# A change to a kernel

A Trainium2 kernel in raw Bass. Each change is traced through the code before it is run; then its result is given, and at the end why.

## The inputs

The reference program's inputs, by name, type and shape:

~~~text
L0_attn_X: float32 [2, 2048, 512]
L0_attn_ln_g: float32 [512]
L0_attn_ln_b: float32 [512]
L0_attn_Wq: float32 [512, 512]
L0_attn_bq: float32 [512]
L0_attn_Wk: float32 [512, 512]
L0_attn_bk: float32 [512]
L0_attn_Wv: float32 [512, 512]
L0_attn_bv: float32 [512]
L0_attn_Wo: float32 [512, 512]
L0_attn_bo: float32 [512]
L0_ffn_gate_up_packed: int32 [2816, 64]
L0_ffn_gate_up_scales: float16 [4, 2816]
L0_ffn_down_packed: int32 [512, 176]
L0_ffn_down_scales: float16 [11, 512]
~~~

## The kernel

This version passes the check below. Parts that the changes do not touch are left out, as marked.

~~~python
import concourse.bass as bass
import concourse.mybir as mybir
F32 = mybir.dt.float32
F32R = mybir.dt.float32r
F16 = mybir.dt.float16
BF16 = mybir.dt.bfloat16
I32 = mybir.dt.int32
U16 = mybir.dt.uint16
ALU = mybir.AluOpType
ACT = mybir.ActivationFunctionType
AX = mybir.AxisListType
B, S, D, H, DH = 2, 2048, 512, 16, 32
T = B * S
I = 1408
IC = I // 128
KC = D // 128
NT = T // 512
SC = float(1.0 / (32.0 ** 0.5))
NEG = -1.0e30
XS = 256.0
BASE = 16512
C0 = 7936
WD0 = C0 + 45056
A0 = C0 + 90112
X0 = A0 + 45056
H0 = X0 + 32768
XB0 = H0 + 20480
XR0 = XB0 + 8192
QS0 = A0
KP0 = C0 + 65536
LAG = 9
NE = 4
class Signal:
    def __init__(self, nc, name, step=1):
        self.sem, self.step, self.n, self.turn = nc.alloc_semaphore(name), step, 0, {}
    def up(self, key=None):
        self.n += self.step
        if key is not None:
            self.turn[key] = self.n
        return self.sem, self.step
    def at(self, key):
        return self.sem, self.turn.get(key, 0)
    def now(self):
        return self.sem, self.n
    def mark(self, key):
        self.turn[key] = self.n
class Ring:
    def __init__(self, banks):
        self.banks, self.took, self.place = banks, [], {}
    def take(self, key):
        if key not in self.place:
            self.place[key] = len(self.took)
            self.took.append(key)
        n = self.place[key]
        return self.banks[n % len(self.banks)], self.took[n - len(self.banks)] if n >= len(self.banks) else None
    def of(self, key):
        return self.banks[self.place[key] % len(self.banks)]
class Eng:
    def __init__(self, e):
        self.e, self.seen = e, {}
    def wait_ge(self, sem, value):
        if self.e is not None:
            assert value > 0, sem.name
            if self.seen.get(sem.name, 0) < value:
                self.seen[sem.name] = value
                self.e.wait_ge(sem, value)
    def then_inc(self, sem, value):
        return self
    def matmul(self, *a, **k):
        return self.e.matmul(*a, **k) if self.e else self
    def transpose(self, *a, **k):
        return self.e.transpose(*a, **k) if self.e else self
    def activation(self, *a, **k):
        return self.e.activation(*a, **k) if self.e else self
    def tensor_tensor(self, *a, **k):
        return self.e.tensor_tensor(*a, **k) if self.e else self
    def tensor_scalar(self, *a, **k):
        return self.e.tensor_scalar(*a, **k) if self.e else self
    def scalar_tensor_tensor(self, *a, **k):
        return self.e.scalar_tensor_tensor(*a, **k) if self.e else self
    def tensor_copy(self, *a, **k):
        return self.e.tensor_copy(*a, **k) if self.e else self
    def reduce_max(self, *a, **k):
        return self.e.reduce_max(*a, **k) if self.e else self
    def reciprocal(self, *a, **k):
        return self.e.reciprocal(*a, **k) if self.e else self
    def bn_stats(self, *a, **k):
        return self.e.bn_stats(*a, **k) if self.e else self
    def bn_aggr(self, *a, **k):
        return self.e.bn_aggr(*a, **k) if self.e else self
    def memset(self, *a, **k):
        return self.e.memset(*a, **k) if self.e else self
    def affine_select(self, *a, **k):
        return self.e.affine_select(*a, **k) if self.e else self
    def block_transpose(self, *a):
        return self.e.transpose(*a) if self.e else self
    def dma_start(self, *a, **k):
        return self.e.dma_start(*a, **k) if self.e else self
class Prog:
    def __init__(self, nc, a):
        self.nc, self.a, self.nuid = nc, a, 0
        self.xa = nc.dram_tensor("xa", [T, D], F32).ap()
        self.xc = nc.dram_tensor("xc", [T, D], F32).ap()
        self.dg = nc.dram_tensor("dg", [IC, 128, 1024], F16).ap()
        self.dd = nc.dram_tensor("dd", [IC, 128, 2 * D], F32).ap()
        self.dk = nc.dram_tensor("dk", [32, 4 * S], F16).ap()
        bank = [nc.alloc_psum_tensor(f"ps{i}", [128, 512], F32) for i in range(2)]
        pair = [nc.alloc_psum_tensor(f"pp{i}", [128, 2, 512], F32) for i in range(3)]
        self.b = [bank[0][:, :], bank[1][:, :]] + [pair[i][:, n, :] for i in range(3) for n in range(2)]
        self.signals = []
        self.constants()
# ... lines 112 to 118 left out
        self.out = Out(self)
    def at(self, shape, dt, off):
        self.nuid += 1
        return self.nc.alloc_sbuf_tensor_at(f"sb{self.nuid}", list(shape), dt, offset=BASE + off)
    def sign(self, name, step=1):
        s = Signal(self.nc, name, step)
        self.signals.append(s)
        return s
    def constants(self):
        o = 0
        def take(shape, dt, size):
            nonlocal o
            t = self.at(shape, dt, o)
            o += (size + 31) // 32 * 32
            return t
# ... lines 134 to 138 left out
        self.ones = take([128, 32], F32, 128)
# ... lines 140 to 146 left out
        self.bias = take([128, 4, 4], F32, 64)
        self.bvb = take([128, 512], F32, 2048)
        self.bob = take([128, 512], F32, 2048)
        self.sg = take([128, 22, 4], F32, 352)
        self.sd = take([128, 4, 11], F32, 176)
        self.junk = take([128, 512], BF16, 1024)
        assert o <= C0
    def ffn_memory(self):
        self.wg = self.at([128, IC, KC, 2, 128], F16, C0 + 22528)
        self.wd = self.at([128, IC, 2, D], F32R, WD0)
        self.x1 = [self.at([128, KC, 512], F16, X0 + 8192 * i) for i in range(2)]
        self.x2 = [self.at([128, KC, 512], F16, X0 + 8192 * i + 4096) for i in range(2)]
        self.acc = [[self.at([128, 512], F32, A0 + 6144 * u + 2048 * i) for i in range(3)] for u in range(2)]
        self.tmp = [self.at([128, 512], F32, A0 + 12288 + 2048 * i) for i in range(2)]
        self.ysb = [self.at([128, 512], F32, A0 + 16384 + 2048 * i) for i in range(4)]
        self.h1 = [self.at([128, 512], F32R, H0 + 2048 * i) for i in range(3)]
        self.h2 = [self.at([128, 512], F32R, H0 + 6144 + 2048 * i) for i in range(3)]
        self.sil = [self.at([128, 512], F32, H0 + 12288 + 2048 * i) for i in range(2)]
        self.h = [self.at([128, 512], F32, H0 + 16384 + 2048 * i) for i in range(2)]
        self.xb = [self.at([128, 512], F32, XB0 + 2048 * i) for i in range(4)]
        self.xr = [self.at([128, 512], F32, XR0 + 2048 * i) for i in range(4)]
        self.marks = self.at([32, 4, 512], F16, H0)
        self.rows = self.at([16, 128], F32, XR0 + 7168)
        o = X0 + 16384
        self.pk = self.at([128, IC, 192], I32, o)
        self.vv = self.at([128, 4, 768], U16, o + 8448)
        self.w32 = [self.at([128, 4, 128], F32, XR0 + 2048 * i) for i in range(2)]
        self.t1 = [self.at([128, 384], U16, XR0 + 4096 + 1536 * i) for i in range(2)]
        self.sc16 = self.at([11, 2816 + 512], F16, A0 + 24576 + 13312)
        self.sc32 = self.at([11, 2816 + 512], F32, A0 + 24576)
    def attention_memory(self):
        self.qs = self.at([128, 4, 2, S], F16, QS0)
        self.ks = self.at([128, 4, 2, S], F16, C0)
        self.v = self.at([128, 16, D], F32, C0 + 32768)
        o = QS0 + 32768
        self.kp = [self.at([128, 4, S], F16, KP0), self.at([128, 4, S], F16, o)]
        self.qp = [self.at([128, 4, S], F16, o + 65536 - 49152 * i) for i in range(2)]
        self.avn = self.qs[:, :, :, :].rearrange("p g a s -> p g (a s)").bitcast(F32)
def rsqrt_dve(e, p, out, x, scale, eps, mult, w, done=None, key=None):
    V = p.V
    v, g, t = w[:, 0, :], w[:, 1, :], w[:, 2, :]
    e.wait_ge(*V.now())
    e.tensor_scalar(v, x, scale / mult ** 2, eps / mult ** 2, ALU.mult, ALU.add).then_inc(*V.up())
    yield
    e.wait_ge(*V.now())
    e.tensor_scalar(t.bitcast(I32), v.bitcast(I32), 1, None, ALU.logical_shift_right).then_inc(*V.up())
    yield
    e.wait_ge(*V.now())
# ... lines 195 to 207 left out
def norm_dve(e, p, ready, done, key, scale=1.0, eps=1e-5):
    V = p.V
    st, mv, rs, w = p.st, p.mv, p.rs, p.w4
    for tb in range(4):
# ... lines 212 to 219 left out
    for tb in range(4):
# ... lines 221 to 242 left out
        self.ring, self.Y = Ring(p.b[0:4]), p.b[4:8]
# ... lines 244 to 271 left out
        for tt in range(NT):
# ... lines 273 to 318 left out
    def norm_v(self, tt):
        return [("stat", tt, tb) for tb in range(4)] + [("isd", tt)] * 13
    def norm_a(self, tt):
        return [("apply", tt, tb) for tb in range(4)]
    def gated(self, n):
        return (self.last_h if n == NT * IC - 1 else self.h_made).at(n)
    def split(self, n):
        return (self.last_h2 if n == NT * IC - 1 else self.h2_made).at(n)
    def wide(self, m):
        return (self.scaled if m % 3 == 2 else self.widened).at(m)
    def final(self, tt):
        return self.ph == 1 and tt == NT - 1
    def finish_a(self, tt):
        return [("square", tt, tb) for tb in range(4)]
    def finish_v(self, tt):
        return [("rms", tt)] * 12
    def finish_y(self, tt):
        return [("last", tt, tb) for tb in range(4)]
    def slots(self, tt):
        out = {}
        def place(events, quarters, counts):
            events = list(events)
            for at, k in zip(quarters, counts):
                out.setdefault(at, []).extend(events[:k])
                events = events[k:]
            assert not events
        def v(*chunks):
            return [(i, c) for i in chunks for c in (0, 1)]
        def a(*chunks):
            return [(i, c) for i in chunks for c in (2, 3)]
# ... lines 349 to 361 left out
    def evacuated(self, tt, i, c, u):
        by = self.ev_act if c == 0 or (c == 1 and u == 1) else self.ev_dve
        return by.at((tt, i, c, u))
    def bank_free(self, key):
        what, *at = key
        if what == "group":
            return self.evacuated(*at)
        if what == "turn":
            return self.x2_made.at(tuple(at))
        i, part = divmod(at[0], 3)
        return self.w_kept.at(at[0]) if part < 2 else self.wl_kept.at(i)
    def acc_ready(self, n, c, u):
        tt, i = divmod(n, IC)
        if c == 2 and u == 1:
            return self.added.at(n)
        return self.evacuated(tt, i, c - 1, u) if not (c == 1 and u == 1) else self.ev_act.at((tt, i, 0, 1))
def ffn_pe(e, p, f):
    ring = f.ring
    for what, *at in f.plan:
# ... lines 381 to 428 left out
        elif what == "down":
# ... lines 430 to 436 left out
            if i == 0 and tt == 0:
                e.wait_ge(*(f.vec_kept.at(0) if f.deq else p.out.y_made.at((1, 15))))
            if f.deq:
                e.wait_ge(*f.wl_kept.at(i))
# ... lines 441 to 443 left out
            e.matmul(y, h1[:, c], p.wd[:, i, 1, :], start=False, stop=False)
            e.matmul(y, h2[:, c], p.wd[:, i, 0, :], start=False, stop=i == IC - 1).then_inc(*f.down_done.up((n, tb)))
def widen_act(e, p, f, m):
    i, part = divmod(m, 3)
    if part == 2:
        return
    o = 384 * (i % 2) + 128 * part
    e.wait_ge(p.V.sem, f.decoded.turn.get(i, 0))
    if m >= 2:
        e.wait_ge(*f.w_turned.at(m - 2))
    e.activation(p.w32[m % 2][:, :, :].rearrange("p g (q b) -> p g q b", b=4),
                 p.vv[:, :, o:o + 128].bitcast(F16).rearrange("p b (g q) -> p g q b", g=4), ACT.Copy,
                 scale=16384.0).then_inc(*f.widened.up(m))
def ffn_act(e, p, f, plan):
    for what, *at in plan:
        if what == "scales":
            e.wait_ge(*f.sc_in.at("all"))
            e.activation(p.sc32[0:4, 0:2816], p.sc16[0:4, 0:2816], ACT.Copy).then_inc(*f.sc_wide.up(0))
            e.activation(p.sc32[0:11, 2816:3328], p.sc16[0:11, 2816:3328], ACT.Copy, scale=16384.0).then_inc(
                *f.sc_wide.up(1))
            e.wait_ge(*f.sc_turned.at(0))
            e.activation(p.sg[:, :, :].rearrange("p a b -> p (a b)"), p.b[4][:, 0:88], ACT.Copy,
                         scale=1.0 / XS).then_inc(
                *f.sc_kept.up(0))
            e.wait_ge(*f.sc_turned.at(1))
            e.activation(p.sd[:, :, :].rearrange("p a b -> p (a b)"), p.b[5][:, 0:44], ACT.Copy).then_inc(
                *f.sc_kept.up(1))
        elif what == "turn":
            tt, c = at
            e.wait_ge(*f.turned.at((tt, c)))
            if tt >= 2 and c == 0:
                e.wait_ge(*f.gu_done.at((tt - 2, IC - 1, KC - 1, 1)))
            e.activation(p.x1[tt % 2][:, c, :], f.ring.of(("turn", tt, c)), ACT.Copy, scale=XS).then_inc(
                *f.x1_made.up((tt, c)))
        elif what == "scaled":
            widen_act(e, p, f, at[0])
        elif what == "weight":
# ... lines 481 to 483 left out
            if part < 2:
                e.activation(p.wg[:, IC - 1 - i, :, part, :], bank.rearrange("p (g o) -> p g o", g=4), ACT.Copy).then_inc(
                    *f.w_kept.up(at[0]))
            else:
                e.activation(p.wd[:, i, 0, :], bank, ACT.Copy).then_inc(*f.w_kept.up(at[0]))
            if at[0] + 2 < 3 * IC:
                widen_act(e, p, f, at[0] + 2)
# ... lines 491 to 586 left out
def ffn_dve(e, p, f, plan, gens):
    V = p.V
    for what, *at in plan:
# ... lines 590 to 606 left out
        elif what == "turn":
# ... lines 608 to 611 left out
            e.scalar_tensor_tensor(p.x2[tt % 2][:, c, :], f.ring.of(("turn", tt, c)), XS, p.x1[tt % 2][:, c, :],
                                   ALU.mult, ALU.subtract).then_inc(*f.x2_made.up((tt, c)))
        elif what == "weight":
            i, part = divmod(at[0], 3)
            if part == 2:
                e.wait_ge(*f.w_kept.at(at[0]))
                e.tensor_tensor(p.wd[:, i, 1, :], f.ring.of(("weight", at[0])), p.wd[:, i, 0, :],
                                ALU.subtract).then_inc(*f.wl_kept.up(i))
        elif what == "vectors":
            e.wait_ge(*f.vec_turned.at(0))
            e.tensor_copy(p.bias[:, :, :].rearrange("p a b -> p (a b)"), p.b[7][:, 0:16]).then_inc(*f.vec_kept.up(0))
            e.wait_ge(*f.vec_kept.now())
            e.tensor_scalar(p.bias[:, 2, :], p.bias[:, 2, :], SC, None, ALU.mult).then_inc(*f.vec_kept.up(1))
        elif what == "evac":
            tt, i, c, u = at
            n = tt * IC + i
            if c == 0 or (c == 1 and u == 1):
                continue
            a = p.acc[u][n % 3][:, :]
            e.wait_ge(*f.gu_done.at((tt, i, c, u)))
            if f.deq:
                e.wait_ge(*f.sc_kept.at(0))
            e.wait_ge(*f.acc_ready(n, c, u))
            e.scalar_tensor_tensor(a, f.ring.of(("group", *at)), p.sg[:, IC * u + i, c:c + 1], a, ALU.mult,
                                   ALU.add).then_inc(*f.ev_dve.up((tt, i, c, u)))
        elif what == "settle":
            if f.ph == 1:
                for q in range(4):
                    e.wait_ge(*p.out.stored[q].at((1, 3)))
        elif what == "silu":
# ... lines 642 to 644 left out
            elif n == NT * IC - 1:
                e.wait_ge(*f.silu_done.at(n))
                e.wait_ge(*f.ev_dve.at((NT - 1, IC - 1, 3, 1)))
                e.wait_ge(*f.h2_made.at(n - 2))
                e.tensor_tensor(p.h[n % 2][:, :], p.sil[n % 2][:, :], p.acc[1][n % 3][:, :], ALU.mult).then_inc(
                    *f.last_h.up(n))
        elif what == "h2" and at[0] == NT * IC - 1:
# ... lines 652 to 675 left out
def isd_dve(e, p, f, tt):
    yield from rsqrt_dve(e, p, p.rs[:, :], p.mv[:, :, 1], 1.0, 1e-5, 1.0, p.w4)
    e.wait_ge(*p.V.now())
    e.scalar_tensor_tensor(p.w4[:, 0, :], p.mv[:, :, 0], -1.0, p.rs[:, :], ALU.mult, ALU.mult).then_inc(*f.isd_made.up(tt))
    yield
def gate_dve(e, p, f, n):
    e.wait_ge(*f.silu_done.at(n))
    e.wait_ge(*f.ev_dve.at((n // IC, n % IC, 3, 1)))
    if n >= 2:
        e.wait_ge(*f.h2_made.at(n - 2))
    e.tensor_tensor(p.h[n % 2][:, :], p.sil[n % 2][:, :], p.acc[1][n % 3][:, :], ALU.mult).then_inc(*f.h_made.up(n))
def constants_pool(e, p):
    c = p.set_signals
    e.memset(p.idf[:, :], 0.0).then_inc(*c.up("i0"))
    e.memset(p.mS[:, :], 0.0).then_inc(*c.up("s0"))
    e.memset(p.mT[:, :], 0.0).then_inc(*c.up("t0"))
    e.memset(p.ones[:, :], 1.0).then_inc(*c.up())
    e.wait_ge(*c.at("i0"))
    e.affine_select(out=p.idf[:, :], in_=p.idf[:, :], compare_op=ALU.not_equal, fill=1.0, base=0,
                    pattern=[[-1, 128]], channel_multiplier=1).then_inc(*c.up("identity"))
    e.wait_ge(*c.at("s0"))
    e.affine_select(out=p.mS[:, :], in_=p.mS[:, :], compare_op=ALU.is_ge, fill=NEG, base=0,
                    pattern=[[-1, 128]], channel_multiplier=1).then_inc(*c.up())
# ... lines 699 to 705 left out
    for s in range(2):
        e.wait_ge(*c.now())
        e.affine_select(out=p.marks[:, :, :], in_=p.marks[:, :, :], compare_op=ALU.not_equal, fill=1.0,
                        base=-4 * s, pattern=[[-1, 4], [0, 512]], channel_multiplier=1).then_inc(*c.up("marks"))
def halves(f, n):
    if f.deq and n < IC:
        return (slice(0, 256), (n, "half")), (slice(256, 512), n)
    return (slice(0, 512), n),
def ffn_pool(e, p, f, plan):
    for what, *at in plan:
# ... lines 716 to 744 left out
        elif what == "silu":
            n = at[0]
            if not (f.deq and n < IC) and n < NT * IC - 1:
# ... lines 748 to 751 left out
                if n == IC:
                    e.wait_ge(*f.h_made.at(n - 1))
                e.tensor_tensor(p.h[n % 2][:, :], p.sil[n % 2][:, :], p.acc[1][n % 3][:, :], ALU.mult).then_inc(
                    *f.h_made.up(n))
        elif what == "last" and at[0] < NT - 1:
# ... lines 757 to 759 left out
            e.wait_ge(*f.res_in.at(tt))
            e.tensor_tensor(x, x, p.ysb[tb][:, :], ALU.add).then_inc(*f.x_out.up((tt, tb)))
        elif what == "h2" and at[0] < NT * IC - 1:
            n = at[0]
            e.wait_ge(*f.h1_made.at(n))
            if n >= 3:
                e.wait_ge(*f.down_done.at((n - 3, 3)))
            for x, key in halves(f, n):
                e.tensor_tensor(p.h2[n % 3][:, x], p.h[n % 2][:, x], p.h1[n % 3][:, x], ALU.subtract).then_inc(
                    *f.h2_made.up(key))
def weight_pieces(p, i):
    return ((p.wg[:, IC - 1 - i, :, :, :].rearrange("p a b c -> p (a b c)"), p.dg[i]),
            (p.wd[:, i, :, :].rearrange("p a b -> p (a b)").bitcast(F32), p.dd[i]))
def ffn_load_sp(e, p, f, tt):
    if tt >= 1:
        e.wait_ge(*f.turned.at((tt - 1, KC - 1)))
    if f.ph == 1:
        e.wait_ge(*p.out.stored[tt % 4].at((tt // 4, 3)))
    for tb in range(4):
        e.dma_start(p.xb[tb][:, :], f.src[tt, tb]).then_inc(*f.x_in.up(tt))
def first_sp(e, p, f):
    a = p.a
    ffn_load_sp(e, p, f, 0)
    e.dma_start(p.sc16[0:4, 0:2816], a["L0_ffn_gate_up_scales"]).then_inc(*f.sc_in.up())
    e.dma_start(p.sc16[0:11, 2816:3328], a["L0_ffn_down_scales"]).then_inc(*f.sc_in.up("all"))
    gu = a["L0_ffn_gate_up_packed"].rearrange("(u i p) w -> u p i w", u=2, p=128)
    for u in range(2):
# ... lines 787 to 790 left out
    for n, name in enumerate(("ln_g", "ln_b", "bq", "bk")):
        e.dma_start(p.rows[4 * n:4 * n + 4, :], a[f"L0_attn_{name}"].rearrange("(c p) -> c p", p=128)).then_inc(
            *f.vec_in.up())
    e.dma_start(p.bvb[:, :], a["L0_attn_bv"].partition_broadcast(128)).then_inc(*f.vec_in.up())
    e.dma_start(p.bob[:, :], a["L0_attn_bo"].partition_broadcast(128)).then_inc(*f.vec_in.up("all"))
    e.wait_ge(*p.set_signals.at("marks"))
# ... lines 797 to 832 left out
class Qkv:
    def __init__(self, p):
        self.p = p
        self.raw = [[p.at([128, KC, D], F32, o) for o in raw]
                    for raw in ((A0 + 24576, A0 + 32768, A0 + 65536), (C0 + 24576, C0, XR0))]
        o = QS0 + 32768
        self.wh = [p.at([128, KC, D], F32R, o + 16384 * i) for i in range(3)]
        self.wl = [p.at([128, KC, D], F32R, o + 16384 * i + 8192) for i in range(3)]
        self.wh[2], self.wl[2] = self.wl[2], self.wh[2]
        self.xnt = [p.at([128, 512], F32, KP0 + 16384 + 2048 * i) for i in range(2)]
        self.q32 = [p.at([128, 512], F32, KP0 + 20480 + 2048 * i) for i in range(2)]
        xo = [KP0, o + 49152]
        self.xh = [p.at([128, KC, 512], F32R, xo[i]) for i in range(2)]
        self.xl = [p.at([128, KC, 512], F32R, xo[i] + 8192) for i in range(2)]
        self.x_in = p.sign("q_x_in", 16)
        self.w_in = [p.sign(f"q_w_in{n}", 16) for n in range(3)]
        names = ("normed", "turned", "xnt_made", "xh_made", "xl_made", "wh_made", "wl_made", "proj_done", "q_wide",
                 "q_hi", "q_lo", "v_made")
        (self.normed, self.turned, self.xnt_made, self.xh_made, self.xl_made, self.wh_made, self.wl_made,
         self.proj_done, self.q_wide, self.q_hi, self.q_lo, self.v_made) = (p.sign("q_" + x) for x in names)
        self.src = p.xa.rearrange("(b n t p) d -> b n t p d", b=B, t=4, p=128)
        self.ring = [Ring(p.b[2:8]) for _ in range(B)]
    def load_sp(self, e, b, tt):
        p = self.p
        e.wait_ge(*p.f[0].stored.at(4 * b + tt))
        if tt:
            e.wait_ge(*self.turned.at((b, tt - 1, 3)))
        for tb in range(4):
            e.dma_start(p.xb[tb][:, :], self.src[b, tt, tb]).then_inc(*self.x_in.up((b, tt)))
    def weight_sp(self, e, b, n):
        w = self.p.a["L0_attn_" + ("Wq", "Wk", "Wv")[n]].rearrange("(c p) n -> p c n", p=128)
        e.dma_start(self.raw[b][n][:, :, :], w).then_inc(*self.w_in[n].up(b))
    def norm(self, e, b, tt):
        yield from norm_dve(e, self.p, self.x_in.at((b, tt)), self.normed, (b, tt), 1.0 + 1e-5, 1e-10)
    def order(self, b):
        f = self.p.f[0]
        tail = (f.finish_a(NT - 1), f.finish_v(NT - 1), f.finish_y(NT - 1)) if b == 0 else ([], [], [])
        yield "turn", 0, 0
        yield "turn", 0, 1
        yield "split", 1, 0
        yield "turn", 0, 2
        yield "turn", 0, 3
        yield "split", 0, 0
        yield "load", 1
        yield "split", 1, 1
        yield "split", 0, 1
        yield "split", 1, 2
        yield "split", 1, 3
        yield "split", 0, 2
        yield "split", 0, 3
        if b == 0:
            yield from (("split", 2, c) for c in range(KC))
        yield from (("tail", x) for x in tail[0])
        if b == 0:
            yield from [("norm", 1)] * 8
        beside = {1: [("tail", x) for x in tail[1] + tail[2]] + [("norm", 1)] * 8}
        if b:
            beside.update({4: [("split", 2, 0), ("split", 2, 1)], 5: [("split", 2, 2)], 6: [("split", 2, 3)]})
        for tt in range(4):
            norms = 24 if tt < 3 else 0
            if tt == 3:
                yield "stack", 0
            for g in range(8 if tt < 3 else 2):
                yield "features", tt, g // 2, 1 - g % 2
                if tt == 0:
                    yield from beside.get(g, ())
                    norms -= (8 if b else 16) if g == 1 else 0
                for _ in range(4):
                    if norms:
                        norms -= 1
                        yield "norm", tt + 1
            if tt < 3:
                for tb in range(4):
                    yield "values", tt, tb
                    yield "turn", tt + 1, tb
            if tt < 2:
                yield "load", tt + 2
    def bank_free(self, b, key):
        what, *at = key
        if what == "features":
            return self.q_wide.at((b, *at))
        return self.v_made.at((b, *at))
def qkv_project(e, p, b, tt, key, lh, ll, rh, rl):
    q = p.qkv
    bank, before = q.ring[b].take(key)
# ... lines 918 to 928 left out
def values_pe(e, p, b, tt, tb):
    q, i, c0 = p.qkv, tt % 2, slice(128 * tb, 128 * tb + 128)
    e.wait_ge(*q.wl_made.at((b, 2, 3)))
    yield from qkv_project(e, p, b, tt, ("values", tt, tb), lambda c: q.xh[i][:, c, c0], lambda c: q.xl[i][:, c, c0],
                           lambda c: q.wh[2][:, c, :], lambda c: q.wl[2][:, c, :])
def features_pe(e, p, b, tt, f, n):
    q, i, fs = p.qkv, tt % 2, slice(128 * f, 128 * f + 128)
    e.wait_ge(*q.wl_made.at((b, n, f)))
    yield from qkv_project(e, p, b, tt, ("features", tt, f, n), lambda c: q.wh[n][:, c, fs],
                           lambda c: q.wl[n][:, c, fs], lambda c: q.xh[i][:, c, :], lambda c: q.xl[i][:, c, :])
def qkv_pe(e, p, b):
    q = p.qkv
    for what, *at in q.order(b):
# ... lines 942 to 954 left out
        elif what == "features":
            tt, f, n = at
            if tt == 0 and f == 0 and n == 1:
                if b == 0:
                    e.wait_ge(*p.f[0].y_copied.at((NT - 1, 3)))
                else:
                    e.wait_ge(*p.out.y_made.at((0, 15)))
            for _ in features_pe(e, p, b, *at):
                pass
# ... lines 964 to 966 left out
def qkv_act(e, p, b):
    q = p.qkv
    for what, *at in q.order(b):
        if what == "turn":
# ... lines 971 to 977 left out
            e.activation(q.xnt[c % 2][:, :], p.b[c % 2], ACT.Identity, scale=p.bias[:, 0, c:c + 1],
                         bias=p.bias[:, 1, c:c + 1]).then_inc(*q.xnt_made.up((b, tt, c)))
        elif what == "split":
            n, f = at
            x = slice(128 * f, 128 * f + 128)
            e.wait_ge(*q.w_in[n].at(b))
            if n == 2 and b:
                for s in p.out.stored[0:2]:
                    e.wait_ge(*s.at((0, 3)))
            if n == 0:
                e.wait_ge(*q.wl_made.at((b, 1, f)))
            e.activation(q.wh[n][:, :, x], q.raw[b][n][:, :, x], ACT.Copy).then_inc(*q.wh_made.up((b, n, f)))
        elif what == "tail":
            ffn_act(e, p, p.f[0], at)
        elif what == "features":
            features_act(e, p, b, *at)
def features_act(e, p, b, tt, f, n):
    q = p.qkv
    s = (4 * tt + f) * 2 + 1 - n
    e.wait_ge(*q.proj_done.at((b, "features", tt, f, n)))
    if s >= 2:
        e.wait_ge(*q.q_lo.at((b, *divmod(s // 2 - 1, 4), n)))
    e.activation(q.q32[s % 2][:, :], q.ring[b].of(("features", tt, f, n)), ACT.Identity,
                 scale=SC if n == 0 else 1.0, bias=p.bias[:, 2 + n, f:f + 1]).then_inc(
        *q.q_wide.up((b, tt, f, n)))
def qkv_dve(e, p, b):
    q = p.qkv
    gens = {}
    for what, *at in q.order(b):
        if what == "turn":
            tt, c = at
            i = tt % 2
            e.wait_ge(*q.xnt_made.at((b, tt, c)))
            if c == 0 and tt >= 2:
                e.wait_ge(*q.proj_done.at((b, "values", tt - 2, 3)))
            elif c == 0 and tt == 1 and b:
                for s in p.out.stored:
                    e.wait_ge(*s.at((0, 3)))
            elif c == 0 and tt == 0 and b == 0:
                e.wait_ge(*p.f[0].w_out.at("all"))
            e.tensor_copy(q.xh[i][:, c, :], q.xnt[c % 2][:, :]).then_inc(*q.xh_made.up((b, tt, c)))
            e.wait_ge(*q.xh_made.now())
            e.tensor_tensor(q.xl[i][:, c, :], q.xnt[c % 2][:, :], q.xh[i][:, c, :], ALU.subtract).then_inc(
                *q.xl_made.up((b, tt, c)))
        elif what == "split":
            n, f = at
            x = slice(128 * f, 128 * f + 128)
            e.wait_ge(*q.wh_made.at((b, n, f)))
            e.tensor_tensor(q.wl[n][:, :, x], q.raw[b][n][:, :, x], q.wh[n][:, :, x], ALU.subtract).then_inc(
                *q.wl_made.up((b, n, f)))
        elif what == "tail":
            ffn_dve(e, p, p.f[0], at, gens)
        elif what == "norm":
            if at[0] not in gens:
                gens[at[0]] = q.norm(e, b, at[0])
            next(gens[at[0]], 0)
        elif what == "features":
            features_dve(e, p, b, *at)
        elif what == "values":
            values_dve(e, p, b, *at)
def features_dve(e, p, b, tt, f, n):
    q = p.qkv
    s = ((4 * tt + f) * 2 + 1 - n) % 2
    e.wait_ge(*q.q_wide.at((b, tt, f, n)))
    if b == 0 and f == 2:
        e.wait_ge(*p.f[0].final_out.at((NT - 1, 0)))
    e.tensor_copy((p.qs, p.ks)[n][:, f, 0, 512 * tt:512 * tt + 512], q.q32[s][:, :]).then_inc(
        *q.q_hi.up((b, tt, f, n)))
def values_dve(e, p, b, tt, tb):
    q = p.qkv
    e.wait_ge(*q.proj_done.at((b, "values", tt, tb)))
    e.tensor_tensor(p.v[:, 4 * tt + tb, :], q.ring[b].of(("values", tt, tb)), p.bvb[:, :], ALU.add).then_inc(
        *q.v_made.up((b, tt, tb)))
def qkv_pool(e, p, b):
    q = p.qkv
    for what, *at in q.order(b):
        if what == "tail":
            ffn_pool(e, p, p.f[0], at)
        elif what == "features":
            features_pool(e, p, b, *at)
def features_pool(e, p, b, tt, f, n):
    q = p.qkv
    s = ((4 * tt + f) * 2 + 1 - n) % 2
    dst, ts = (p.qs, p.ks)[n], slice(512 * tt, 512 * tt + 512)
    e.wait_ge(*q.q_hi.at((b, tt, f, n)))
    e.tensor_tensor(dst[:, f, 1, ts], q.q32[s][:, :], dst[:, f, 0, ts], ALU.subtract).then_inc(
        *q.q_lo.up((b, tt, f, n)))
def qkv_sp(e, p, b):
    q = p.qkv
    for what, *at in q.order(b):
        if what == "load":
            q.load_sp(e, b, at[0])
        elif what == "tail":
            ffn_sp(e, p, p.f[0], at)
        elif what == "stack":
            p.att.stack_sp(e, b, 0, slice(0, 1536), "first")
# ... lines 1074 to 1101 left out
    def bank(self, b, n, j):
        s, w = 4 * n + j, self.wide[b]
        if s < w:
            return 3 + (s + 1) % 3, s - 3
        k = (s - w) % 6
        return (k, s - 6 if s >= w + 6 else None) if k < 3 else (3 + (w + k + 1) % 3, s - 6)
    def place(self, n):
        g = 3 * len(self.steps) // 4
        if n < g:
            return n % NE, n - NE
        i = (n - g) % (NE + 2)
        return i, n - NE - 2 if n >= g + NE + 2 else g - NE + i if i < NE else None
    def offset(self, n):
        hg, qt, kt = self.steps[n]
        return max(0, kt - 4 * qt) * 128
# ... lines 1117 to 1137 left out
    def last_step(self, hg):
        return 40 * hg + 39
# ... lines 1140 to 1168 left out
        def unit():
            got = next(units, None)
            if got is None:
                return False
            for ev in got[0]:
                if ev[0] == "rows":
                    rowed.add(ev[1:])
                out.append(ev)
                if ev == ("rows", 0, 1):
                    out.append(("stack", 1))
            spent[0] += got[1]
            return True
        def advance(w):
            work[0] += w
            if parts:
                out.append(parts.pop(0))
                spent[0] += 450 if out[-1][0] == "invert" else 0
            while spent[0] < min(first + work[0] * pace * 2, 40000 + work[0] * pace) and unit():
                pass
# ... lines 1188 to 1194 left out
        for tb in range(4):
# ... lines 1196 to 1198 left out
        first = spent[0]
# ... lines 1200 to 1227 left out
        after = out[out.index(("rows", 3, 3)):]
# ... lines 1229 to 1232 left out
    def sum_up(self, out, parts, n):
        out.append(("total", n))
        hg, qt, kt = self.steps[n]
        if kt == 4 * qt + 3:
            parts += [("invert", hg, qt, c) for c in range(3)] + [("none",)] * 4 + [("level", hg, qt)]
class MaxRing:
    def __init__(self, p):
        self.banks, self.took, self.place, self.prev, self.at = [p.b[0], p.b[1]], [], {}, {}, -1
        self.third = p.b[2]
        self.last = {}
    def begin(self):
        if len(self.banks) == 2:
            self.banks.append(self.third)
    def take(self, key):
        if key not in self.place:
            self.at = (self.at + 1) % len(self.banks)
            self.place[key] = self.at
            self.prev[key] = self.last.get(self.at)
            self.last[self.at] = key
        return self.of(key), self.prev[key]
    def of(self, key):
        return (self.banks + [self.third])[self.place[key]]
def att_bank_free(p, b, key):
    return p.att.max_red.at((b, *key[1:])) if key[0] == "max" else p.att.row_kept.at((b, *key[1:]))
def att_pe(e, p, b):
    t, q = p.att, p.qkv
    ring, AV, RS = t.mring[b], p.b[6], p.b[7]
    values = {}
# ... lines 1261 to 1464 left out
def add_steps(e, p, b, n, made, many=2):
    t, off = p.att, p.att.offset(n)
    for h in range(4 // many):
        c = slice(many * h, many * h + many)
        e.wait_ge(*t.av_done.at((b, n - 1)))
        e.wait_ge(*t.exp_done.at((b, n, many * h + many - 1)))
        x = t.E[t.place(n - 1)[0]][:, c, off:512]
        e.tensor_tensor(x, x, t.E[t.place(n)[0]][:, c, off:512], ALU.add).then_inc(*made.up((b, n, h)))
# ... lines 1473 to 1493 left out
def att_sp(e, p, b):
    t = p.att
    for what, *at in t.plan[b]:
        if what == "stack":
            t.stack_sp(e, b, at[0], slice(0 if at[0] else 1536, S))
        elif what == "rows":
# ... lines 1500 to 1503 left out
            if s.n:
                e.wait_ge(*s.now())
            e.wait_ge(*t.row_kept.at((b, hg, qt)))
            for j in range(1, 4):
                e.dma_start(p.qp[i][96:128, j, x], p.qp[i][96:128, 0, x]).then_inc(*s.up((b, hg, qt)))
        elif what == "wo":
            for j in range(4):
                e.wait_ge(*t.stacked[1][j].at((b, 3)))
            e.dma_start(p.out.wraw[:, :, :], p.a["L0_attn_Wo"].rearrange("(c p) n -> p c n", p=128)).then_inc(
                *p.out.w_in.up(b))
class Out:
    def __init__(self, p):
        self.p = p
        o = QS0 + 32768
        self.wraw = p.at([128, KC, D], F32, C0)
        self.wh, self.wl = (p.at([128, KC, D], F32R, C0 + 8192 + 8192 * i) for i in range(2))
        self.ah = [p.at([128, KC, 512], F32R, x) for x in (KP0, o)]
        self.al = [p.at([128, KC, 512], F32R, x + 8192) for x in (KP0, o)]
        self.xr = [[p.at([128, 512], F32, (o + 32768 if i < 12 or b == 0 else XR0 - 24576) + 2048 * i)
                    for i in range(16)] for b in range(B)]
        self.w_in = p.sign("o_w_in", 16)
        self.x_in = [p.sign(f"o_x_in{q}", 16) for q in range(4)]
        self.stored = [p.sign(f"o_stored{q}", 16) for q in range(4)]
        (self.wh_made, self.low_made, self.ah_made, self.al_made, self.biased, self.done, self.y_made) = (
            p.sign("o_" + x) for x in ("wh_made", "low_made", "ah_made", "al_made", "biased", "done", "y_made"))
        self.src = p.xa.rearrange("(b n t p) d -> b n t p d", b=B, t=4, p=128)
        self.dst = p.xc.rearrange("(b n t p) d -> b n t p d", b=B, t=4, p=128)
    def beside(self, b):
        return [0, 0, 0] + [2] * 12 + [99]
def out_wo_act(e, p, b, c):
    o = p.out
    e.wait_ge(*o.w_in.at(b))
    e.activation(o.wh[:, c, :], o.wraw[:, c, :], ACT.Copy).then_inc(*o.wh_made.up((b, c)))
def out_wo_pool(e, p, b, c):
    o = p.out
    e.wait_ge(*o.wh_made.at((b, c)))
    e.tensor_tensor(o.wl[:, c, :], o.wraw[:, c, :], o.wh[:, c, :], ALU.subtract).then_inc(*o.low_made.up((b, "w", c)))
def out_split_act(e, p, b, q, c):
    o = p.out
    e.wait_ge(*p.att.normed.at((b, c, q)))
    if q >= 2:
        e.wait_ge(*o.done.at((b, 4 * (q - 2) + 3)))
    elif q == 1:
        e.wait_ge(*p.att.exp_done.at((b, 159, 3)))
    else:
        e.wait_ge(*p.att.exp_done.at((b, p.att.last_step(2), 3)))
    e.activation(o.ah[q % 2][:, c, :], p.avn[:, c, 512 * q:512 * q + 512], ACT.Copy).then_inc(*o.ah_made.up((b, q, c)))
def out_split_low(e, p, b, q, c, made):
    o = p.out
    e.wait_ge(*o.ah_made.at((b, q, c)))
    e.tensor_tensor(o.al[q % 2][:, c, :], p.avn[:, c, 512 * q:512 * q + 512], o.ah[q % 2][:, c, :],
                    ALU.subtract).then_inc(*made.up((b, q, c)))
def out_pe(e, p, b):
    o, t = p.out, p.att
    for n in range(16):
        q, tb = divmod(n, 4)
        i, c0 = q % 2, slice(128 * tb, 128 * tb + 128)
        if n >= 8:
            e.wait_ge(*o.y_made.at((b, n - 8)))
        elif n == 0:
            e.wait_ge(*t.max_red.at((b, "end")))
# ... lines 1565 to 1568 left out
        for c in range(KC):
# ... lines 1570 to 1573 left out
            k = e.matmul(p.b[n % 8], o.al[i][:, c, c0], o.wh[:, c, :], start=False, stop=c == KC - 1)
        k.then_inc(*o.done.up((b, n)))
def out_act(e, p, b):
    for n in range(0, 12, 4):
        for c in range(KC):
            out_split_act(e, p, b, n // 4 + 1, c)
    if b:
        e.wait_ge(*p.f[0].squared.at((NT - 1, 3)))
        e.activation(p.ss[:, :], p.ss[:, :], ACT.Silu, scale=0.0).then_inc(*p.f[1].squared.up("table"))
def out_dve(e, p, b):
    o = p.out
    beside = p.qkv.norm(e, 1, 0) if b == 0 else norm_dve(e, p, p.f[1].x_in.at(0), p.f[1].normed, (0,))
    for n in range(16):
        q, tb = divmod(n, 4)
        if tb == 0 and q < 3:
            for c in range(KC):
                out_split_low(e, p, b, q + 1, c, o.al_made)
        x = o.xr[b][n][:, :]
        e.wait_ge(*o.done.at((b, n)))
        e.wait_ge(*o.biased.at((b, n)))
        e.tensor_tensor(x, p.b[n % 8], x, ALU.add).then_inc(*o.y_made.up((b, n)))
        for _ in range(o.beside(b)[n]):
            next(beside, 0)
def out_pool(e, p, b):
    o = p.out
    for n in range(16):
        x = o.xr[b][n][:, :]
        e.wait_ge(*o.x_in[n // 4].at(b))
        e.tensor_tensor(x, x, p.bob[:, :], ALU.add).then_inc(*o.biased.up((b, n)))
def out_sp(e, p, b):
    o, t, f = p.out, p.att, p.f[1]
# ... lines 1605 to 1611 left out
        for tb in range(4):
# ... lines 1613 to 1616 left out
    e.wait_ge(*o.low_made.at((b, "w", 3)))
    if b == 0:
        for n in (1, 0, 2):
            p.qkv.weight_sp(e, 1, n)
    else:
        e.wait_ge(*p.f[0].w_out.at("all"))
    first = [x for i in range(IC) for x in ((i, 0), (i, 1)) if x[0] < IC - 1 and (x[1] == 0 or i < 5)]
    first += [(9, 1), (10, 1)]
    for n in range(16):
        if b == 1:
            for i, u in first[2 * n:2 * n + 2]:
                load_piece_sp(e, p, f, i, u)
            if n == 12:
                e.wait_ge(*o.done.at((1, 11)))
                for i in range(5, 9):
                    load_piece_sp(e, p, f, i, 1)
        e.wait_ge(*o.y_made.at((b, n)))
        e.dma_start(o.dst[b, n // 4, n % 4], o.xr[b][n][:, :]).then_inc(*o.stored[n // 4].up((b, 3)))
    if b == 1:
        load_piece_sp(e, p, f, IC - 1, 0)
def load_piece_sp(e, p, f, i, u):
    s, d = weight_pieces(p, i)[u]
    e.dma_start(s, d).then_inc(*(f.wg_in, f.wd_in)[u][i].up(0))
def tensor_program(e, p):
    ffn_pe(e, p, p.f[0])
    for b in range(B):
        qkv_pe(e, p, b)
        att_pe(e, p, b)
        out_pe(e, p, b)
    ffn_pe(e, p, p.f[1])
def vector_program(e, p):
    ffn_dve(e, p, p.f[0], p.f[0].plan, {})
    for b in range(B):
        qkv_dve(e, p, b)
        att_dve(e, p, b)
        out_dve(e, p, b)
    ffn_dve(e, p, p.f[1], p.f[1].plan, {})
def scalar_program(e, p):
    ffn_act(e, p, p.f[0], p.f[0].plan)
    for b in range(B):
        qkv_act(e, p, b)
        att_act(e, p, b)
        out_act(e, p, b)
    ffn_act(e, p, p.f[1], p.f[1].plan)
def gpsimd_program(e, p):
    constants_pool(e, p)
    ffn_pool(e, p, p.f[0], p.f[0].plan)
    for b in range(B):
        qkv_pool(e, p, b)
        att_pool(e, p, b)
        out_pool(e, p, b)
    ffn_pool(e, p, p.f[1], p.f[1].plan)
def sync_program(e, p):
    first_sp(e, p, p.f[0])
    ffn_sp(e, p, p.f[0], p.f[0].plan)
    for b in range(B):
        qkv_sp(e, p, b)
        att_sp(e, p, b)
        out_sp(e, p, b)
    ffn_sp(e, p, p.f[1], p.f[1].plan)
    e.wait_ge(*p.f[1].stored.at(NT - 1))
def program(nc, a):
    p = Prog(nc, a)
    for engine in (tensor_program, vector_program, scalar_program, gpsimd_program, sync_program):
# ... lines 1681 to 1685 left out
        def _(e):
            sync_program(Eng(e), p)
        @block.tensor
        def _(e):
            tensor_program(Eng(e), p)
        @block.vector
        def _(e):
            vector_program(Eng(e), p)
        @block.scalar
        def _(e):
            scalar_program(Eng(e), p)
        @block.gpsimd
        def _(e):
            gpsimd_program(Eng(e), p)
_INS = ["L0_attn_X", "L0_attn_ln_g", "L0_attn_ln_b", "L0_attn_Wq", "L0_attn_bq", "L0_attn_Wk", "L0_attn_bk",
        "L0_attn_Wv", "L0_attn_bv", "L0_attn_Wo", "L0_attn_bo", "L0_ffn_gate_up_packed", "L0_ffn_gate_up_scales",
        "L0_ffn_down_packed", "L0_ffn_down_scales"]
def kernel(**inputs):
# ... lines 1704 to 1708 left out
    for name in _INS:
        x = np.ascontiguousarray(inputs[name])
        arrays[name] = x
        a[name] = nc.dram_tensor(name, x.shape, mybir.dt.from_np(x.dtype), kind="ExternalInput").ap()
    a["out"] = nc.dram_tensor("out", (B, S, D), F32, kind="ExternalOutput").ap()
# ... lines 1714 to 1717 left out
~~~

## The check

Each version is built for the chip and then run in the instruction-level simulator with its race detector on. The run must end, and the outputs must be finite and agree with the reference within bounds. A version can fail by a data race, a semaphore race, a deadlock, NaN or inf, wrong values, a read of memory that it has not written, or a refusal by the build. The simulator fills memory that was never written with NaN and refuses most reads of bytes that still belong to an earlier tile.

## Change 1, to the kernel above

~~~diff
--- before.py
+++ after.py
@@ -1,7 +1,6 @@
 import concourse.bass as bass
 import concourse.mybir as mybir
 F32 = mybir.dt.float32
-F32R = mybir.dt.float32r
 F16 = mybir.dt.float16
 BF16 = mybir.dt.bfloat16
 I32 = mybir.dt.int32
@@ -18,6 +17,8 @@
 SC = float(1.0 / (32.0 ** 0.5))
 NEG = -1.0e30
 XS = 256.0
+HS = 256.0
+PS = 64.0
 BASE = 16512
 C0 = 7936
 WD0 = C0 + 45056
@@ -102,7 +103,7 @@
         self.xa = nc.dram_tensor("xa", [T, D], F32).ap()
         self.xc = nc.dram_tensor("xc", [T, D], F32).ap()
         self.dg = nc.dram_tensor("dg", [IC, 128, 1024], F16).ap()
-        self.dd = nc.dram_tensor("dd", [IC, 128, 2 * D], F32).ap()
+        self.dd = nc.dram_tensor("dd", [IC, 128, 2 * D], F16).ap()
         self.dk = nc.dram_tensor("dk", [32, 4 * S], F16).ap()
         bank = [nc.alloc_psum_tensor(f"ps{i}", [128, 512], F32) for i in range(2)]
         pair = [nc.alloc_psum_tensor(f"pp{i}", [128, 2, 512], F32) for i in range(3)]
@@ -153,14 +154,14 @@
         assert o <= C0
     def ffn_memory(self):
         self.wg = self.at([128, IC, KC, 2, 128], F16, C0 + 22528)
-        self.wd = self.at([128, IC, 2, D], F32R, WD0)
+        self.wd = self.at([128, IC, 2, D], F16, WD0)
         self.x1 = [self.at([128, KC, 512], F16, X0 + 8192 * i) for i in range(2)]
         self.x2 = [self.at([128, KC, 512], F16, X0 + 8192 * i + 4096) for i in range(2)]
         self.acc = [[self.at([128, 512], F32, A0 + 6144 * u + 2048 * i) for i in range(3)] for u in range(2)]
         self.tmp = [self.at([128, 512], F32, A0 + 12288 + 2048 * i) for i in range(2)]
         self.ysb = [self.at([128, 512], F32, A0 + 16384 + 2048 * i) for i in range(4)]
-        self.h1 = [self.at([128, 512], F32R, H0 + 2048 * i) for i in range(3)]
-        self.h2 = [self.at([128, 512], F32R, H0 + 6144 + 2048 * i) for i in range(3)]
+        self.h1 = [self.at([128, 512], F16, H0 + 2048 * i) for i in range(3)]
+        self.h2 = [self.at([128, 512], F16, H0 + 6144 + 2048 * i) for i in range(3)]
         self.sil = [self.at([128, 512], F32, H0 + 12288 + 2048 * i) for i in range(2)]
         self.h = [self.at([128, 512], F32, H0 + 16384 + 2048 * i) for i in range(2)]
         self.xb = [self.at([128, 512], F32, XB0 + 2048 * i) for i in range(4)]
@@ -459,12 +460,13 @@
         if what == "scales":
             e.wait_ge(*f.sc_in.at("all"))
             e.activation(p.sc32[0:4, 0:2816], p.sc16[0:4, 0:2816], ACT.Copy).then_inc(*f.sc_wide.up(0))
-            e.activation(p.sc32[0:11, 2816:3328], p.sc16[0:11, 2816:3328], ACT.Copy, scale=16384.0).then_inc(
+            e.activation(p.sc32[0:11, 2816:3328], p.sc16[0:11, 2816:3328], ACT.Copy, scale=16384.0 * HS).then_inc(
                 *f.sc_wide.up(1))
             e.wait_ge(*f.sc_turned.at(0))
-            e.activation(p.sg[:, :, :].rearrange("p a b -> p (a b)"), p.b[4][:, 0:88], ACT.Copy,
-                         scale=1.0 / XS).then_inc(
-                *f.sc_kept.up(0))
+            e.activation(p.sg[:, 0:IC, :].rearrange("p a b -> p (a b)"), p.b[4][:, 0:44], ACT.Copy,
+                         scale=1.0 / XS).then_inc(*f.sc_kept.up("gate"))
+            e.activation(p.sg[:, IC:2 * IC, :].rearrange("p a b -> p (a b)"), p.b[4][:, 44:88], ACT.Copy,
+                         scale=1.0 / (XS * HS)).then_inc(*f.sc_kept.up(0))
             e.wait_ge(*f.sc_turned.at(1))
             e.activation(p.sd[:, :, :].rearrange("p a b -> p (a b)"), p.b[5][:, 0:44], ACT.Copy).then_inc(
                 *f.sc_kept.up(1))
@@ -622,6 +624,7 @@
             e.tensor_copy(p.bias[:, :, :].rearrange("p a b -> p (a b)"), p.b[7][:, 0:16]).then_inc(*f.vec_kept.up(0))
             e.wait_ge(*f.vec_kept.now())
             e.tensor_scalar(p.bias[:, 2, :], p.bias[:, 2, :], SC, None, ALU.mult).then_inc(*f.vec_kept.up(1))
+            e.tensor_scalar(p.bias[:, 0:2, :], p.bias[:, 0:2, :], PS, None, ALU.mult).then_inc(*f.vec_kept.up(2))
         elif what == "evac":
             tt, i, c, u = at
             n = tt * IC + i
@@ -689,7 +692,7 @@
     e.memset(p.idf[:, :], 0.0).then_inc(*c.up("i0"))
     e.memset(p.mS[:, :], 0.0).then_inc(*c.up("s0"))
     e.memset(p.mT[:, :], 0.0).then_inc(*c.up("t0"))
-    e.memset(p.ones[:, :], 1.0).then_inc(*c.up())
+    e.memset(p.ones[:, :], 1.0 / PS).then_inc(*c.up())
     e.wait_ge(*c.at("i0"))
     e.affine_select(out=p.idf[:, :], in_=p.idf[:, :], compare_op=ALU.not_equal, fill=1.0, base=0,
                     pattern=[[-1, 128]], channel_multiplier=1).then_inc(*c.up("identity"))
@@ -769,7 +772,7 @@
                     *f.h2_made.up(key))
 def weight_pieces(p, i):
     return ((p.wg[:, IC - 1 - i, :, :, :].rearrange("p a b c -> p (a b c)"), p.dg[i]),
-            (p.wd[:, i, :, :].rearrange("p a b -> p (a b)").bitcast(F32), p.dd[i]))
+            (p.wd[:, i, :, :].rearrange("p a b -> p (a b)"), p.dd[i]))
 def ffn_load_sp(e, p, f, tt):
     if tt >= 1:
         e.wait_ge(*f.turned.at((tt - 1, KC - 1)))
@@ -836,14 +839,13 @@
         self.raw = [[p.at([128, KC, D], F32, o) for o in raw]
                     for raw in ((A0 + 24576, A0 + 32768, A0 + 65536), (C0 + 24576, C0, XR0))]
         o = QS0 + 32768
-        self.wh = [p.at([128, KC, D], F32R, o + 16384 * i) for i in range(3)]
-        self.wl = [p.at([128, KC, D], F32R, o + 16384 * i + 8192) for i in range(3)]
-        self.wh[2], self.wl[2] = self.wl[2], self.wh[2]
+        self.wh = [p.at([128, KC, D], F16, o + 8192 + 8192 * i) for i in range(3)]
+        self.wl = [p.at([128, KC, D], F16, o + 12288 + 8192 * i) for i in range(3)]
         self.xnt = [p.at([128, 512], F32, KP0 + 16384 + 2048 * i) for i in range(2)]
         self.q32 = [p.at([128, 512], F32, KP0 + 20480 + 2048 * i) for i in range(2)]
         xo = [KP0, o + 49152]
-        self.xh = [p.at([128, KC, 512], F32R, xo[i]) for i in range(2)]
-        self.xl = [p.at([128, KC, 512], F32R, xo[i] + 8192) for i in range(2)]
+        self.xh = [p.at([128, KC, 512], F16, xo[i]) for i in range(2)]
+        self.xl = [p.at([128, KC, 512], F16, xo[i] + 8192) for i in range(2)]
         self.x_in = p.sign("q_x_in", 16)
         self.w_in = [p.sign(f"q_w_in{n}", 16) for n in range(3)]
         names = ("normed", "turned", "xnt_made", "xh_made", "xl_made", "wh_made", "wl_made", "proj_done", "q_wide",
@@ -984,9 +986,7 @@
             if n == 2 and b:
                 for s in p.out.stored[0:2]:
                     e.wait_ge(*s.at((0, 3)))
-            if n == 0:
-                e.wait_ge(*q.wl_made.at((b, 1, f)))
-            e.activation(q.wh[n][:, :, x], q.raw[b][n][:, :, x], ACT.Copy).then_inc(*q.wh_made.up((b, n, f)))
+            e.activation(q.wh[n][:, :, x], q.raw[b][n][:, :, x], ACT.Copy, scale=PS).then_inc(*q.wh_made.up((b, n, f)))
         elif what == "tail":
             ffn_act(e, p, p.f[0], at)
         elif what == "features":
@@ -998,7 +998,7 @@
     if s >= 2:
         e.wait_ge(*q.q_lo.at((b, *divmod(s // 2 - 1, 4), n)))
     e.activation(q.q32[s % 2][:, :], q.ring[b].of(("features", tt, f, n)), ACT.Identity,
-                 scale=SC if n == 0 else 1.0, bias=p.bias[:, 2 + n, f:f + 1]).then_inc(
+                 scale=(SC if n == 0 else 1.0) / PS ** 2, bias=p.bias[:, 2 + n, f:f + 1]).then_inc(
         *q.q_wide.up((b, tt, f, n)))
 def qkv_dve(e, p, b):
     q = p.qkv
@@ -1023,8 +1023,8 @@
             n, f = at
             x = slice(128 * f, 128 * f + 128)
             e.wait_ge(*q.wh_made.at((b, n, f)))
-            e.tensor_tensor(q.wl[n][:, :, x], q.raw[b][n][:, :, x], q.wh[n][:, :, x], ALU.subtract).then_inc(
-                *q.wl_made.up((b, n, f)))
+            e.scalar_tensor_tensor(q.wl[n][:, :, x], q.raw[b][n][:, :, x], PS, q.wh[n][:, :, x], ALU.mult,
+                                   ALU.subtract).then_inc(*q.wl_made.up((b, n, f)))
         elif what == "tail":
             ffn_dve(e, p, p.f[0], at, gens)
         elif what == "norm":
@@ -1041,13 +1041,15 @@
     e.wait_ge(*q.q_wide.at((b, tt, f, n)))
     if b == 0 and f == 2:
         e.wait_ge(*p.f[0].final_out.at((NT - 1, 0)))
+    if b and tt == 0 and f == 0 and n == 1:
+        e.wait_ge(*q.wl_made.at((b, 0, 3)))
     e.tensor_copy((p.qs, p.ks)[n][:, f, 0, 512 * tt:512 * tt + 512], q.q32[s][:, :]).then_inc(
         *q.q_hi.up((b, tt, f, n)))
 def values_dve(e, p, b, tt, tb):
     q = p.qkv
     e.wait_ge(*q.proj_done.at((b, "values", tt, tb)))
-    e.tensor_tensor(p.v[:, 4 * tt + tb, :], q.ring[b].of(("values", tt, tb)), p.bvb[:, :], ALU.add).then_inc(
-        *q.v_made.up((b, tt, tb)))
+    e.scalar_tensor_tensor(p.v[:, 4 * tt + tb, :], q.ring[b].of(("values", tt, tb)), 1.0 / PS ** 2, p.bvb[:, :], ALU.mult,
+                           ALU.add).then_inc(*q.v_made.up((b, tt, tb)))
 def qkv_pool(e, p, b):
     q = p.qkv
     for what, *at in q.order(b):
@@ -1516,9 +1518,9 @@
         self.p = p
         o = QS0 + 32768
         self.wraw = p.at([128, KC, D], F32, C0)
-        self.wh, self.wl = (p.at([128, KC, D], F32R, C0 + 8192 + 8192 * i) for i in range(2))
-        self.ah = [p.at([128, KC, 512], F32R, x) for x in (KP0, o)]
-        self.al = [p.at([128, KC, 512], F32R, x + 8192) for x in (KP0, o)]
+        self.wh, self.wl = (p.at([128, KC, D], F16, C0 + 8192 + 8192 * i) for i in range(2))
+        self.ah = [p.at([128, KC, 512], F16, x) for x in (KP0, o)]
+        self.al = [p.at([128, KC, 512], F16, x + 8192) for x in (KP0, o)]
         self.xr = [[p.at([128, 512], F32, (o + 32768 if i < 12 or b == 0 else XR0 - 24576) + 2048 * i)
                     for i in range(16)] for b in range(B)]
         self.w_in = p.sign("o_w_in", 16)
@@ -1533,6 +1535,8 @@
 def out_wo_act(e, p, b, c):
     o = p.out
     e.wait_ge(*o.w_in.at(b))
+    e.activation(o.wraw[:, c, :], o.wraw[:, c, :], ACT.Copy, scale=PS).then_inc(*o.wh_made.up())
+    e.wait_ge(*o.wh_made.now())
     e.activation(o.wh[:, c, :], o.wraw[:, c, :], ACT.Copy).then_inc(*o.wh_made.up((b, c)))
 def out_wo_pool(e, p, b, c):
     o = p.out
@@ -1591,7 +1595,7 @@
         x = o.xr[b][n][:, :]
         e.wait_ge(*o.done.at((b, n)))
         e.wait_ge(*o.biased.at((b, n)))
-        e.tensor_tensor(x, p.b[n % 8], x, ALU.add).then_inc(*o.y_made.up((b, n)))
+        e.scalar_tensor_tensor(x, p.b[n % 8], 1.0 / PS ** 2, x, ALU.mult, ALU.add).then_inc(*o.y_made.up((b, n)))
         for _ in range(o.beside(b)[n]):
             next(beside, 0)
 def out_pool(e, p, b):
~~~

### Trace

1. The diff in order.
- The name `F32R` goes; `HS` = 256 and `PS` = 64 arrive.
- `dd`, `wd`, `h1`, `h2` become F16.
- Down scales gain HS; `sg` is written in two halves, the second divided by HS, with one more `sc_kept` count.
- `bias[:, 0:2]` is multiplied by PS (`vec_kept` key 2); `ones` becomes 1/PS.
- `weight_pieces` loses its bitcast.
- Qkv `wh`, `wl`, `xh`, `xl` become F16, and the weights move.
- The `wl_made` wait in split 0 goes; splits scale by PS; q/k and v divide by PS**2.
- `features_dve` gains a wait.
- Out operands become F16, `wraw` is scaled in place, and y divides by PS**2.

2. `F32R`. No printed line outside the diff uses it. Left-out lines in att_pe and elsewhere cannot be checked, so no finding rests on them.

3. `wd` and `dd`. One piece of `wd` is 2*512 F16 = 1024 elements = 2048 bytes; `dd[i]` is [128, 1024] F16. Shapes and dtypes match, so the DMA neither casts nor changes its count. The tile is 11*2*512*2 = 22528 bytes at WD0, inside the old range. The pair `wd[:, i, 0]` and `wd[:, i, 1]` is still written by ACT and then by DVE behind `w_kept`. All down matmul operands are F16 on both sides.

4. HS arithmetic. Down weights are multiplied by 256 through `sd`. Up values carry `sg[:, IC:2*IC]` = scale/(XS*HS). Does every part of the up accumulator use it? DVE evacuation indexes `IC * u + i`, so i = 0, 5, 10 at u = 1 give 11, 16, 21, all in the second half. Gate rows 0 to 10 stay unscaled before silu, as the nonlinearity requires. The ACT evacuations are left out but must read some column of the same `sg`. Then h/256 times 256*w restores y. Small h loses little: an fp16 subnormal step near 6e-8, times 256, is about 1.5e-5 absolute.

5. `sc_kept` counts. Key "gate" is 1, key 0 is 2, key 1 is 3. DVE waits `sc_kept.at(0)` = 2, hence both halves. Columns 0:44 and 44:88 are 11*4 each. ACT reads bank 4 twice after the same `sc_turned.at(0)`, so a reuse waiting for key 0 or later covers both reads.

6. `bias`. The copy has count 1, the DVE waits for it, then counts 2 and 3 follow. The new op reads and writes rows 0:2, while its neighbour touches row 2 only, so they are disjoint. PE waits for key 0, which is the bank read. Can ACT read row 0 before count 3? Its first such read is the attention turn, which needs the transposed normalized x. DVE produces the statistics for that later in its program than this op. The `bias` rows 2 and 3 remain unscaled by PS, as q/k addition after division needs.

7. Projection arithmetic. `xnt` carries 64 and `wh` carries 64. `wl` = raw*64 - `wh`. The product carries 4096, and q, k and v divide by 4096 before the bias. A normalized x of 5 becomes 320, far from the fp16 limit, and residuals near 0.03 are normal numbers. The scalar forms used on DVE have at most one PSUM tensor input each, which the Trainium skill's PSUM page permits.

8. Qkv addresses, with o = A0+32768. Each tile is 4*512*2 = 4096 bytes. `wh`: o+8192, o+16384, o+24576. `wl`: o+12288, o+20480, o+28672, ending at o+32768. All are disjoint. `raw[0]` lies at o-8192..o, o..o+8192 and o+32768..o+40960, and none meets them. Before the change, `wh[0]` at o covered `raw[0][1]`, hence the removed wait; that overlap is gone.

9. Did the removed wait also guard batch 1? `raw[1][1]` is C0..C0+8192 and `ks` f = 0 starts at C0. The first write there is features (0, 0, n=1). PE waits only for `wl_made` (1,1,0), while splits (1,1) to (1,3) still read the raw tile. The new wait on `wl_made` (1,0,3) counts past all four n = 1 splits, as (0,3) comes after them in the order. Each `wl_made` also waits for its `wh_made`, so ACT reads are included. No cycle arises: splits of n = 0 precede features on both ACT and DVE.

10. `raw[1][0]` at C0+24576 meets `ks` f = 3, later than that wait. For batch 0, `raw[0][0]` meets `qs` f = 3, whose PE work waits for `wl_made` (0,0,3) first. Closed.

11. What held the new weight bytes before? For batch 0: `sc16`, `x1`/`x2`, and `pk`. The highest late readers are x tiles at token tile 7. ACT's first split follows a turn that waits for PE transposes issued after the FFN; the skill states MATMULs complete in program order. For batch 1, `wh[0]` at o+8192 falls on Out `al[1]`, last read by PE matmul n = 15, which also precedes those transposes.

12. After use: `kp[1]` (o..o+16384) and `qp[1]` (o+16384..o+32768) are filled by stack 1. V weights moved from o+32768 into `qp[1]`. Could stack 1 land before values (3,3) finish? Already `wh[0]` and `wh[1]` lay there, so stack_sp must await late features; whether values of tile 3 precede them sits in left-out lines. The event follows ("rows", 0, 1). This remains open and possible, with no printed line that makes it a fault.

13. Output. `ones` = 1/64 makes sums/64, so `avn` carries 64 if `ones` serves only the row sums; its uses are unseen. `wraw` is scaled in place, ACT waits on `wh_made.now()`, then writes `wh`. Pool waits for the keyed count before reading `wraw`. y divides by 4096 and adds x plus bias, matching 64*64. `ah`, `al`, `wh`, `wl` keep their starts and shrink to 4096 bytes.

14. Weighing: every scale pairs up, dtypes match across each matmul, and the dropped wait is replaced where it guarded `ks`. The riskiest printed access is the `ks` write over `raw[1][1]`, closed by `e.wait_ge(*q.wl_made.at((b, 0, 3)))`. The residual risk is a race of stack 1 with the moved V weights. A pass is forecast.

Verdict before the run: it passes the check (chance of passing: 73 in 100).

### Result

The version failed with a data race.

~~~text
RaceCondition: Single-core race (core 0)
WRITE(sb21_69) without proper synchronization with prior op READ(sb111_159) which is PE instruction #9953, but this WRITE is only synchronized with PE instructions through #9951. The current op is SDMA packets on HWDGE queue of SP (qSPDynamicHW) engines 0,1,2,3,4,5,6,7,8,9,10,11,12,13,14,15 (#592 on engine 0).
Prior Instruction I-14857 :  PE Matmult out=[dt.float32@ps0_set:[[512, 128], [1, 512]]] in=[dt.float16@sb110_158_set:[[2048, 128], [1, 512]], dt.float16@sb111_159_set:[[2048, 128], [1, 128]]] start_tensor_calc=False stop_tensor_calc=False tile_size=(128, 128) tile_position=(0, 0) 
Current Instruction I-968 :  SP DMACopy out=[dt.float16@sb21_69_set+10240:[[11264, 128], [1, 1024]]] in=[dt.float16@dd_set+1310720:[[1024, 128], [1, 1024]]] queue=qSPDynamicHW mode=Copy oob_is_err=True cce_op=AluOpType.bypass single_packet=False ant_dge_precooked=True  update:S[f1_wd_in10]+=16
~~~

## Trying a fix

The write is SP's load of piece 10: `dd` offset 1310720 = 10*128*1024, `wd` offset 10240 = 10*1024 elements. With F16, pieces shrink from 4096 to 2048 bytes, so `wd[:, 10]` moves from C0+86016 to C0+65536 = KP0, where `ah[0]` starts. The read is a PE matmul on `ah[0]` (128 columns) and `wl` (512) into bank 0; #9953 is the reader, #9951 the last one covered. `first` holds (10, 1) at index 16, issued in turn n = 8 after `y_made` (1, 7), while matmul 8 reads `ah[0]`. The old pieces 5 to 8 overlapped `ah[0]` and `al[0]`, hence their wait for `done` (1, 11). Now only piece 10 does: piece 9 ends at C0+65536. It must await the last `ah[0]` reader, n = 11, so it joins that guarded loop.

~~~diff
--- before.py
+++ after.py
@@ -1626,5 +1626,5 @@
         e.wait_ge(*p.f[0].w_out.at("all"))
     first = [x for i in range(IC) for x in ((i, 0), (i, 1)) if x[0] < IC - 1 and (x[1] == 0 or i < 5)]
-    first += [(9, 1), (10, 1)]
+    first += [(9, 1)]
     for n in range(16):
         if b == 1:
@@ -1633,5 +1633,5 @@
             if n == 12:
                 e.wait_ge(*o.done.at((1, 11)))
-                for i in range(5, 9):
+                for i in (5, 6, 7, 8, 10):
                     load_piece_sp(e, p, f, i, 1)
         e.wait_ge(*o.y_made.at((b, n)))
~~~

`done` (1, 11) follows every PE read of `ah[0]`, and quarter 3 uses `ah[1]`. Piece 10 is still loaded exactly once, on its own signal, so no count changes; `first` has 16 entries and ends in turn 7. Pieces 0 to 9 stay below KP0, in bytes the old early pieces also filled. What remains is the second FFN and the final comparison, where left-out uses of `ones`, `sg` or fp16 operands could still hide a fault. Chance of passing: 84 in 100.

The patched version passed the check.

The run confirms that holding piece 10 until `o.done.at((1, 11))` cures the fault, in the simulator with its race detector, since the patched version was not run on a chip. It gives up the early load of that piece, in turn 8. The run does not show that pieces 5 to 8 still need this wait: at F16 they end at C0+63488, below `KP0`, so for `ah[0]` and `al[0]` it is more order than needed.

## Why change 1 failed

The rule comes from the code: a load list keyed by piece index has to be checked again when the piece size changes, since the index stands for a byte range. Before the change, pieces 9 and 10 could go early because they began at KP0+16384, where the F32R `al[0]` ended. A chip would be exposed too: nothing holds the DMA while PE reads, so weights can replace attention operands (not run).

The trace in hindsight. Step 3 says "The tile is 11*2*512*2 = 22528 bytes at WD0, inside the old range." Both the size and the range are right, but the step let that stand for protection. The loads are guarded per piece. Computing WD0 + 2048*i against `KP0`, then indexing `first[2 * n:2 * n + 2]`, would have shown `(10, 1)` outside the `if n == 12:` guard.

Step 13 noted that `ah` keeps its start, yet did not compare it with `wd`. No step visited the piece list and guard in `out_sp`, which are printed.

Step 14 ranked the `ks` write over `raw[1][1]` as riskiest and held it closed by the new wait. Its sentence "The residual risk is a race of stack 1 with the moved V weights." is false: the race that the run reported was a further risk, and the forecast of a pass was wrong. The doubt in step 12 about stack 1 concerns a placement that the patched version keeps; the simulator reported nothing there, which settles nothing about the chip.

To carry over. When a change of dtype, shape or start moves the pieces of a tile that is loaded in pieces into shared memory, recompute each piece's byte range and match it to the waits keyed by piece index; a range inside the old one can still lose its guard.
